# A change to a kernel

A Trainium2 kernel in raw Bass. Each change is traced through the code before it is run; then its result is given, and at the end why.

## The inputs

From the reference program:

~~~python
kernel_name = 'mk_adj_resnorm_d4_adj_256_a24c0c'
~~~

The reference program's inputs, by name, type and shape:

~~~text
x: float32 [4096, 256]
adj: int32 [4096, 4096]
L0_gnn_W: float32 [4, 256, 64]
L0_gnn_a: float32 [4, 128, 1]
L1_gnn_W: float32 [256, 256]
L1_gnn_a1: float32 [64]
L1_gnn_a2: float32 [64]
L2_gnn_W: float32 [256, 256]
L2_gnn_a_src: float32 [256, 1]
L2_gnn_a_dst: float32 [256, 1]
L2_gnn_W_bcdt: float32 [256, 384]
L2_gnn_b_bcdt: float32 [384]
L2_gnn_abp_w: float32 [128, 256]
L2_gnn_abp_b: float32 [256]
L2_gnn_cp_w: float32 [128, 1]
L2_gnn_cp_b: float32 [1]
L2_gnn_W_hz: float32 [256, 1024]
L2_gnn_b_hz: float32 [1024]
L2_gnn_out_w: float32 [512, 256]
L2_gnn_out_b: float32 [256]
L2_gnn_fe1_w: float32 [256, 512]
L2_gnn_fe1_b: float32 [512]
L2_gnn_fe_ln_g: float32 [512]
L2_gnn_fe_ln_b: float32 [512]
L2_gnn_fe2_w: float32 [512, 256]
L2_gnn_fe2_b: float32 [256]
L2_gnn_A: float32 [128]
L2_gnn_D: float32 [1]
L2_gnn_g1_w: float32 [512, 512]
L2_gnn_g1_b: float32 [512]
L2_gnn_g_ln_g: float32 [512]
L2_gnn_g_ln_b: float32 [512]
L2_gnn_g2_w: float32 [512, 256]
L2_gnn_g2_b: float32 [256]
L2_gnn_ln_g: float32 [256]
L2_gnn_ln_b: float32 [256]
L3_gnn_W: float32 [256, 256]
L3_gnn_b: float32 [256]
L3_gnn_a: float32 [256, 1]
~~~

## The kernel

This version passes the check below. Parts that the changes do not touch are left out, as marked.

~~~python
from contextlib import ExitStack
import concourse.bass as bass
from concourse import mybir
ds = bass.ds
ALU = mybir.AluOpType
ACT = mybir.ActivationFunctionType
AX = mybir.AxisListType
RMAX = bass.bass_isa.ReduceOp.max
F32 = mybir.dt.float32
BF16 = mybir.dt.bfloat16
FP8 = mybir.dt.float8e4
U8 = mybir.dt.uint8
U32 = mybir.dt.uint32
I32 = mybir.dt.int32
P = 128
# ... lines 16 to 25 left out
GT = 4
# ... lines 27 to 29 left out
Q = T // BITS
WORDS = GI // 4
ONE = 0x40404040
BIG = 2.0 ** 60
# ... lines 34 to 44 left out
CREDIT = 2
# ... lines 46 to 48 left out
PACKS = 3
PACKING = (T - PACKED_FIRST) // PACKS
def packs_of(at):
    return range(PACKED_FIRST + at * PACKS, PACKED_FIRST + (at + 1) * PACKS) if at < PACKING else ()
def packed_before(at):
    return PACKED_FIRST + min(at, PACKING) * PACKS
# ... lines 55 to 77 left out
        self.sem, self.start, self.local, self.base = sem, 0, 0, 0
# ... lines 79 to 90 left out
def gnn_kernel(nc, A, out, last_layer=3):
    with ExitStack() as ctx:
        def sb(name, shape, dt=F32):
            return ctx.enter_context(nc.sbuf_tensor(name, shape, dt))
        def sem(name):
            return ctx.enter_context(nc.semaphore(name))
        packed = sb("packed", [P, Q, N // 4], U32)
        x = sb("x", [P, T, F])
        hv = sb("hv", [P, T, F + 1])
        h = hv[:, :, 0:F]
        values = sb("values", [P, 2, T, 2 * KW], BF16)
        above = sb("above", [P, 2, Q, GI], FP8)
        rings = sb("rings", [P, CHUNK * 2 * C + 2 * (2 * Q * WORDS)], U32)
        ring = rings[:, CHUNK * 2 * C:].rearrange("p (o s q w) -> p o s q w", o=2, s=2, q=Q)
        edge = rings[:, 0:2 * Q * WORDS].rearrange("p (s q w) -> p s q w", s=2, q=Q)
        pos = ring[:, 0]
        neg = ring[:, 1]
        srow = sb("srow", [P, 2, GI])
        arena = sb("arena", [P, T * F])
        weights = sb("weights", [P, 2, F + 2 * H])
        avec = sb("avec", [P, 2, F])
        bvec = sb("bvec", [P, F])
        scores = sb("scores", [P, 2 * H, T])
        kscores = sb("kscores", [P, H, T])
        kpass = sb("kpass", [P, 2, T])
        emul = sb("emul", [P, 2, H, T])
        cmul = sb("cmul", [P, 2, H, T])
        zrow = sb("zrow", [P, 3, H, T])
        smax = sb("smax", [P, 2, H])
        srcT = sb("srcT", [P, P])
        sums = sb("sums", [P, 2, GT, 2, C])
        quot = sb("quot", [P, 3, GT, C])
        vtmp_pool = sb("vtmp_pool", [P, 2, CHUNK, C])
# ... lines 124 to 131 stand in the diff
        adj_in = arena[:, 0:4096].bitcast(I32).rearrange("p (s n) -> p s n", s=2)
        adj_bf = arena[:, 4096:8192].bitcast(BF16).rearrange("p (t s n) -> p t s n", t=2, s=2)
        packed_bytes = packed[:, :, :].bitcast(U8)
        vroom = values[:, :, :, :].rearrange("p s t c -> p (s t c)").bitcast(F32)
        tiles_room = vroom[:, T * KW:]
        xT = tiles_room[:, 0:QT * F]
        vtmp_dve = tiles_room[:, QT * F:QT * F + CHUNK * 2 * C].rearrange("p (a n c) -> p a n c", a=2, c=C)
        ex = [vroom[:, i * QT * F:(i + 1) * QT * F].rearrange("p (t f) -> p t f", t=QT) for i in range(3)]
        xT = xT.rearrange("p (t k n) -> p t k n", t=QT, k=2)
        class Room:
            def __init__(self, view):
                self.view, self.at = view, 0
            def take(self, *shape):
                n = 1
                for d in shape:
                    n *= d
                piece = self.view[:, self.at:self.at + n]
                self.at += n
                assert self.at <= self.view.shape[1]
                names = "abc"[:len(shape)]
                if len(shape) == 1:
                    return piece
                return piece.rearrange(f"p ({' '.join(names)}) -> p {' '.join(names)}", **dict(zip(names, shape)))
        room = Room(arena[:, :])
        m_fe1, m_fe2 = room.take(2, DI), room.take(4, F)
        m_bdtc, m_abp = room.take(2, 2 * SD + 1), room.take(F)
        m_hz, m_out = room.take(2, 2 * DI), room.take(4, F)
        m_g1 = room.take(4, DI)
# ... lines 160 to 186 left out
        last_room = w2.rearrange("p d n -> p (d n)")
        o_wide = [wide_g, last_room[:, 0:ET * DI].rearrange("p (t c) -> p t c", t=ET)]
        o_T = [wideT, last_room[:, 2 * GI:4 * GI].rearrange("p (b n) -> p b n", b=4)]
        o_tanh = [wide_tanh, last_room[:, 4 * GI:6 * GI].rearrange("p (b n) -> p b n", b=4)]
        o_diff = [diff, x4[:, 0:ET * F].rearrange("p (t f) -> p t f", t=ET)]
        o_base = [base, x4[:, ET * F:2 * ET * F].rearrange("p (t f) -> p t f", t=ET)]
        o_gate = [gate, wide_e[:, 0, :].rearrange("p (t f) -> p t f", t=ET)]
        x3T = [whT, hsT]
        low3 = [henh[:, 0], henh[:, 1]]
        sums3, scores3 = kscores[:, 0, :], kscores[:, 1:2, :]
        ecol = sb("ecol", [P, 64])
        inv2 = sb("inv2", [P, 2, GT])
        b_col, c_neg, c_pos = cmul[:, 0, 0, :], cmul[:, 0, 1, :], cmul[:, 0, 2, :]
        c_abp, c_hz, c_hz_half = ecol[:, 0:2], ecol[:, 2:10], ecol[:, 10:14]
        c_d, c_cp, c_d_twice, c_one = ecol[:, 14:15], ecol[:, 15:16], ecol[:, 28:29], ecol[:, 24:25]
        top_dt, sum_dt, inv_dt, one_c = (ecol[:, i:i + ET] for i in (16, 18, 20, 22))
        ln_full, ln_half = ecol[:, 32:48], ecol[:, 48:64]
        fe_gain, fe_shift, g_gain, g_shift = (ln_half[:, 4 * i:4 * i + 4] for i in range(4))
        bank = [ctx.enter_context(nc.psum_tensor(f"bank{i}", [P, 512], F32)) for i in range(8)]
        ps_a, ps_b, ps_c, ps_d = (bank[i][:, :] for i in (5, 6, 7, 4))
        ps_o1 = [(ps_b, ps_c), (bank[0][:, :], bank[1][:, :])]
        ps_o3 = [(ps_a, ps_c), (bank[0][:, :], bank[1][:, :])]
        ps_o4 = [ps_a, bank[0][:, :]]
        ps_3T, ps_3h = [bank[2][:, :], bank[3][:, :]], [ps_d, ps_b]
        src_dram = [nc.dram_tensor(f"src_dram{l}", [H * T, P], F32)[:, :] for l in range(3)]
        s_x = sem("x_loaded")
        s_w = sem("weights_loaded")
# ... lines 214 to 220 stand in the diff
        s_const = sem("constants_made")
        s_dve = sem("dve_chain")
        s_pool = sem("pool_chain")
        s_elulow = sem("elu_low")
        s_eluadd = sem("elu_added")
        s_eluexp = sem("elu_exp")
        s_var = sem("variance_made")
        s_rstd = sem("rstd_made")
        s_xmade = sem("x_made")
        s_xtps = sem("xt_in_psum")
        s_xt = sem("xt_made")
        s_hps = sem("h_in_psum")
        s_h = sem("h_made")
        s_tanhin = sem("tanh_in_made")
        s_tanh = sem("tanh_made")
        s_srcps = sem("src_in_psum")
        s_src = sem("src_transposed")
        s_srcst = sem("src_stored")
        s_pmax = sem("partition_max")
        s_max = sem("max_made")
        s_shift = sem("shifts_made")
        s_exps = sem("exps_made")
        s_emul = sem("layer3_weights_made")
        s_vfirst = sem("dve_values_made")
        s_vbig, s_vcast, s_vrest = sem("values_multiplied"), sem("values_cast"), sem("values_rest")
        s_vals = sem("values_made")
        s_srow = [sem("srow_loaded0"), sem("srow_loaded1")]
# ... lines 248 to 275 left out
            "gate_in", "gate", "parts", "fused", "var", "rstd", "normed", "x"))
        block = ctx.enter_context(nc.Block())
        SUMS = NG * H + 1
        @block.sync
        def _(sp):
            def load_vector(dst, src):
                sp.dma_start(dst, src.partition_broadcast(P)).then_inc(s_w, 16)
            def load_weights(l):
                if l == 0:
                    for k in range(2):
                        sp.dma_start(weights[:, k, 0:F].rearrange("p (h d) -> p h d", h=H),
                                     A["L0_gnn_W"][:, k * P:(k + 1) * P, :].rearrange("h p d -> p h d"))\
                            .then_inc(s_w, 16)
                    for s in range(2):
                        for hd in range(H):
                            load_vector(avec[:, s, hd * D:(hd + 1) * D], A["L0_gnn_a"][hd, s * D:(s + 1) * D, 0])
                    return
                sp.dma_start(weights[:, :, 0:F], A[f"L{l}_gnn_W"].rearrange("(k p) f -> p k f", p=P))\
                    .then_inc(s_w, 16)
                if l == 1:
                    for s, name in enumerate(("L1_gnn_a1", "L1_gnn_a2")):
                        for hd in range(H):
                            load_vector(avec[:, s, hd * D:(hd + 1) * D], A[name])
                elif l == 2:
                    load_vector(avec[:, 0, :], A["L2_gnn_a_src"][:, 0])
                    load_vector(avec[:, 1, :], A["L2_gnn_a_dst"][:, 0])
                else:
                    load_vector(bvec[:, :], A["L3_gnn_b"])
# ... lines 304 to 310 stand in the diff
                sp.wait_ge(s_src, l + 1)
                sp.dma_start(src_dram[l], srcT[:, :]).then_inc(s_srcst, 16)
                sp.wait_ge(s_srcst, 16 * (l + 1))
                flat = src_dram[l].rearrange("a b -> (a b)")
                def load(slot, grp):
                    sp.dma_start(srow[:, slot, :], flat[ds(grp * GI, GI)].partition_broadcast(P))\
                        .then_inc(s_srow[slot], 16)
                def load_next(gg, slot):
                    sp.wait_ge(s_above, (gg * 2 + (l * H * NG + slot - 1)) * BITS)
                    load(slot, gg * 2 + slot)
                if l == 2:
                    load(0, 0)
                    load(1, 1)
                    for g in range(2, NG):
                        sp.wait_ge(E.relu, (g - 1) * (BITS * Q))
                        load(g % 2, g)
                    return
                load(0, 0)
                load(1, NG * FRONT[1][0] + FRONT[1][1] if l == 0 else 1)
                first = 1
                if l == 0:
                    for at in range(1, len(FRONT) - 1):
                        for t in packs_of(at - 1):
                            if t > PACKED_FIRST:
                                load_adj(t)
                        p, g = FRONT[at + 1]
                        sp.wait_ge(s_above, at * BITS)
                        load((at + 1) % 2, p * NG + g)
                    first = len(FRONT) // 2
                load_weights(l + 1)
                with sp.Fori(first, H * NG // 2) as gg:
                    for slot in range(2):
                        load_next(gg, slot)
            def e_matrices():
                sp.wait_ge(s_packed, T + CREDIT)
                bcdt = A["L2_gnn_W_bcdt"].rearrange("(k p) f -> p k f", p=P)
                sp.dma_start(m_bdtc[:, :, 0:SD], bcdt[:, :, 0:SD]).then_inc(E.weights, 16)
                sp.dma_start(m_bdtc[:, :, SD:2 * SD], bcdt[:, :, 2 * SD:3 * SD]).then_inc(E.weights, 16)
                for name, m in (("fe1_w", m_fe1), ("W_hz", m_hz), ("fe2_w", m_fe2), ("out_w", m_out),
                                ("g1_w", m_g1)):
                    sp.dma_start(m, A[f"L2_gnn_{name}"].rearrange("(k p) f -> p k f", p=P)).then_inc(E.weights, 16)
                sp.dma_start(m_abp, A["L2_gnn_abp_w"]).then_inc(E.weights, 16)
            def e_rows():
                sp.wait_ge(s_unit, (H + H - 1) * UNITS + CREDIT)
                sp.dma_start(m_g2, A["L2_gnn_g2_w"].rearrange("(k p) f -> p k f", p=P)).then_inc(E.weights, 16)
                sp.dma_start(w_c, A["L2_gnn_W_bcdt"].rearrange("(k p) f -> p k f", p=P)[:, :, SD:2 * SD])\
                    .then_inc(E.rows, 16)
                for dst, src in ((row_A, A["L2_gnn_A"]), (row_cp, A["L2_gnn_cp_w"][:, 0]),
# ... lines 359 to 364 left out
                    sp.dma_start(dst, src.partition_broadcast(P)).then_inc(E.rows, 16)
                for name, c in (("abp_b", c_abp), ("b_hz", c_hz), ("fe_ln_g", ln_full[:, 0:4]),
                                ("fe_ln_b", ln_full[:, 4:8]), ("g_ln_g", ln_full[:, 8:12]),
                                ("g_ln_b", ln_full[:, 12:16])):
                    sp.dma_start(c, A[f"L2_gnn_{name}"].rearrange("(c p) -> p c", p=P),
                                 allow_slow_non_contiguous=True).then_inc(E.rows, 16)
            sp.dma_start(x[:, :, :], A["x"].rearrange("(t p) f -> p t f", p=P)).then_inc(s_x, 16)
# ... lines 372 to 374 left out
            for l in range(4):
# ... lines 376 to 379 left out
                if l == 2:
                    sp.wait_ge(s_h, T * 3 + 1)
# ... lines 382 to 384 left out
                if l == 2:
                    sp.wait_ge(s_exps, 3)
                    sp.dma_start(row["ln_b"], A["L2_gnn_ln_b"].partition_broadcast(P)).then_inc(E.last_row, 16)
                    score_rows(2)
                    sp.wait_ge(E.uT, 4 * EG)
# ... lines 390 to 392 left out
            with sp.Fori(0, QUADS) as q:
                sp.wait_ge(s_xmade, q * QT + (T * NORMS[4] + QT))
                sp.dma_start(out[ds(q * (QT * P), QT * P), :].rearrange("(t p) f -> p t f", p=P),
                             x[:, ds(q * QT, QT), :]).then_inc(s_out, 16)
            sp.wait_ge(s_out, 16 * QUADS)
# ... lines 398 to 401 left out
            factor, hd = (emul[:, kind, p:p + 1], p) if l < 3 else (emul[:, 0, 1:2], 2 * p + kind)
            e = factor[:, :, ds(j0, n)].rearrange("p a n -> p n a")
            part = [values[:, slot, ds(j0, n), kind * KW + i * C:kind * KW + (i + 1) * C] for i in range(PARTS)]
            eng.tensor_copy(big[:, :, D:C], e)
            eng.tensor_tensor(big[:, :, 0:D], h[:, ds(j0, n), hd * D:(hd + 1) * D],
                              e.to_broadcast([P, n, D]), ALU.mult).then_inc(chain.sem, 1)
            eng.wait_ge(chain.sem, chain.next())
            eng.nop(nofuse=True)
            eng.tensor_copy(part[0], big).then_inc(chain.sem, 1)
            eng.wait_ge(chain.sem, chain.next())
            eng.nop(nofuse=True)
            eng.tensor_tensor(rest, big, part[0], ALU.subtract).then_inc(chain.sem, 1)
            eng.wait_ge(chain.sem, chain.next())
            eng.nop(nofuse=True)
            eng.tensor_copy(part[1], rest).then_inc(chain.sem, 1)
            eng.wait_ge(chain.sem, chain.next())
            eng.nop(nofuse=True)
            return eng.tensor_tensor(part[2], rest, part[1], ALU.subtract)
        VALUE_LINKS = 4
        def first_tiles(l, u):
            out = []
            for kind, vtmp in enumerate((vtmp_dve, vtmp_pool)):
                j = slice(u * CHUNK, (u + 1) * CHUNK)
                factor, hd = (emul[:, kind, 0:1, j], 0) if l < 3 else (emul[:, 0, 1:2, j], kind)
                part = [values[:, 0, j, kind * KW + i * C:kind * KW + (i + 1) * C] for i in range(PARTS)]
                out.append((vtmp, factor.rearrange("p a n -> p n a"), h[:, j, hd * D:(hd + 1) * D], part))
            return out
        @block.gpsimd
# ... lines 430 to 435 stand in the diff
            pool.wait_ge(s_pool, chain.next())
            pool.affine_select(out=ident[:, :], in_=ident[:, :], compare_op=ALU.not_equal, fill=1.0,
                               base=0, pattern=[[-1, P]], channel_multiplier=1).then_inc(s_pool, 1)
            pool.wait_ge(s_pool, chain.next())
            pool.memset(minus_half, -0.5).then_inc(s_pool, 1)
            pool.wait_ge(s_pool, chain.next())
            for k in range(BITS):
                last = pool.tensor_scalar(powers[:, k, :], ident[:, :], float(2 ** k), None, ALU.mult)
            last.then_inc(s_const, 1)
            chain.settle()
            def make_rstd(l, q, st=lnst):
                pool.wait_ge(s_var, q + (NORMS[l] * QUADS + 1))
                pool.nop(nofuse=True)
                pool.tensor_scalar(st[:, :, 8:9], st[:, :, 7:8], EPS, None, ALU.add).then_inc(s_pool, 1)
                pool.wait_ge(s_pool, chain.next())
                pool.tensor_tensor(st[:, :, 9:10], st[:, :, 8:9],
                                   minus_half.unsqueeze(2).to_broadcast([P, QT, 1]), ALU.pow)\
                    .then_inc(s_rstd, 1)
            def rstd_of_quads(l):
                for q in range(1, QUADS):
                    make_rstd(l, q, lnst2[:, q % 2])
                chain.settle()
            def global_max(l):
                n = H if l < 2 else 1
                pool.wait_ge(s_pmax, l + 1)
                pool.partition_all_reduce(smax[:, 1, 0:n], smax[:, 0, 0:n], P, RMAX).then_inc(s_max, 1)
            def quotient(l, p, g, par, at=None):
                at = p * NG + g if at is None else at
                pool.wait_ge(s_quot, at + (TURN[l] * H * NG + CREDIT))
# ... lines 465 to 502 left out
            def front():
# ... lines 504 to 508 left out
                pool.wait_ge(s_unit, (NG + 1) * BITS + CREDIT)
# ... lines 510 to 516 left out
            def attention(l):
# ... lines 518 to 522 left out
                for p in range(2 if l == 0 else 0, PASSES[l] - (l == 3)):
# ... lines 524 to 535 left out
                    pool.wait_ge(s_unit, p * UNITS + (CREDIT + TURN[l] * H * UNITS))
# ... lines 537 to 648 left out
        def _(act):
# ... lines 650 to 659 left out
            def elu_exp(q):
                act.wait_ge(s_quot, H * NG - NG + CREDIT + q + 1)
                if q >= 3:
                    act.wait_ge(s_eluadd, q - 2)
                act.activation(ex[q % 3], h[:, q * QT:(q + 1) * QT, :], ACT.Relu, scale=-1.0).then_inc(s_elulow, 1)
                act.wait_ge(s_elulow, q + 1)
                act.activation(ex[q % 3], ex[q % 3], ACT.Exp, scale=-1.0).then_inc(s_eluexp, 1)
            def stats(l):
# ... lines 668 to 672 left out
                if l == 2:
                    act.activation(b_col, emul[:, 0, 0, :], ACT.Exp)
                    act.activation(emul[:, 1, 0, :], emul[:, 0, 0, :], ACT.Exp, scale=SLOPES[2]).then_inc(s_exps, 1)
                elif l < 3:
                    act.activation(e[:, 1], e[:, 0], ACT.Exp, scale=SLOPES[l])
                    act.activation(e[:, 0], e[:, 0], ACT.Exp)
                    act.activation(c, c, ACT.Exp).then_inc(s_exps, 1)
                else:
                    act.activation(emul[:, 0, 0, :], emul[:, 0, 0, :], ACT.Exp).then_inc(s_exps, 1)
            def first_cast(l, u, i):
                for kind, (vtmp, _, _, part) in enumerate(first_tiles(l, u)):
                    act.wait_ge((s_vbig, s_vrest)[i], first_values_before(l) + 2 * u + kind + 1)
                    act.activation(part[i], vtmp[:, i], ACT.Copy).then_inc(s_vcast, 1)
                    yield
            def group(l, p, gg, par, first=False, at=None):
                if at is None:
                    sides, rows = gg * (2 * BITS) + (p * UNITS + par * BITS), gg * 16 + p * (NG // 2) * 16
                else:
                    sides, rows = at * BITS, at // 2 * 16
                def above_of(k, qs):
                    if qs[0] == 0:
                        act.wait_ge(s_sides, sides + (l * H * UNITS + k - 1 + CREDIT))
                        if not first:
                            act.nop(nofuse=True)
                    for q in qs:
                        last = act.activation(above[:, k % 2, q, :], srow[:, par, :], ACT.Relu, scale=BIG,
                                              bias=kpass[:, p % 2, k * Q + q:k * Q + q + 1], saturate=False)
                    if qs[-1] == Q - 1:
                        last.then_inc(s_above, 1)
                def row_there():
                    act.wait_ge(s_srow[par], rows + (l * H * NG // 2 + 1) * 16)
                if not first:
                    row_there()
# ... lines 706 to 711 stand in the diff
                    if k > 0:
                        above_of(k, range(Q))
                    next(one)
                    if k > 0:
                        above_of(k + 1, (0,))
                    next(one)
                    if k > 0:
                        above_of(k + 1, (1,))
                    next(two)
                    next(two)
                    if k > 0:
                        above_of(k + 1, (2, 3))
                    else:
# ... lines 725 to 730 stand in the diff
            def attention(l):
                scores_of(l, 0)
                if l == 0:
                    scores_of(0, 1)
                    for at, (p, g) in enumerate(FRONT):
                        group(0, p, None, at % 2, first=(at == 0), at=at)
                else:
                    for par in range(2):
                        group(l, 0, 0, par, first=(par == 0))
                    with act.Fori(1, NG // 2) as gg:
                        for par in range(2):
                            group(l, 0, gg, par)
                for p in range(1, H):
                    if l > 0 or p > 1:
                        scores_of(l, p)
                    with act.Fori(1 if l == 0 and p == 1 else 0, NG // 2) as gg:
                        for par in range(2):
                            group(l, p, gg, par)
            def first_casts3():
                for u in range(BITS // 2):
                    for i in range(2):
                        for _ in first_cast(3, u, i):
                            pass
            def row_exp(g):
                act.wait_ge(E.shifted, g + 1)
                act.activation(srow[:, g % 2, :], srow[:, g % 2, :], ACT.Exp, scale=B2 / 2).then_inc(E.rowexp, 1)
            def relu(m):
# ... lines 758 to 764 left out
                act.activation(w2[:, m % DEPTH, :], srow[:, g % 2, :], ACT.Relu, scale=b_col[:, jt:jt + 1],
                               bias=c_neg[:, jt:jt + 1]).then_inc(E.relu, 1)
# ... lines 767 to 778 left out
            def dense2():
                act.wait_ge(E.ready, 1)
                def gates(i, b):
# ... lines 782 to 785 left out
                    act.activation(uT[:, b, :], ps[:, 0:EI], ACT.Identity, bias=c_hz[:, b:b + 1])
                    act.activation(z_part[:, b % 2, :], ps[:, EI:2 * EI], ACT.Identity, bias=c_hz[:, 4 + b:5 + b])
                    act.activation(z_tanh[:, b % 2, :], ps[:, EI:2 * EI], ACT.Tanh, scale=0.5,
                                   bias=c_hz_half[:, b:b + 1]).then_inc(E.z, 1)
                def linear(half, ps, gain, shift, lin, tanh, made):
                    for b in (2 * half, 2 * half + 1):
                        src = ps[:, (b % 2) * EI:(b % 2 + 1) * EI]
                        act.activation(lin[:, b, :], src, ACT.Identity, scale=gain[:, b:b + 1],
                                       bias=shift[:, b:b + 1])
                        last = act.activation(tanh[:, b, :], src, ACT.Tanh, scale=gain[:, b:b + 1],
                                              bias=shift[:, b:b + 1])
                    last.then_inc(made, 1)
                def scale_rows(g):
                    act.wait_ge(E.inv, g + 1)
                    for it in range(GT):
                        tile = attn[:, g % 2, it, 0:F]
                        last = act.activation(tile, tile, ACT.Copy, scale=inv2[:, g % 2, it:it + 1])
# ... lines 803 to 814 left out
                def gate_tanh(j):
                    tile = o_gate[j // (EG - 1)]
                    act.wait_ge(E.gate_in, j + 1)
                    act.activation(tile, tile, ACT.Tanh, scale=0.5).then_inc(E.gate, 1)
# ... lines 819 to 834 left out
                for i in range(EG):
                    old, j, g = 2 <= i, i - 2, i // 2
                    for slot in range(SLOTS):
# ... lines 838 to 847 left out
                        if slot == 4:
                            for t in range(ET):
                                act.wait_ge(E.top, i * ET + t + 1)
                                act.activation(dt_exp[:, t, :], bdt[:, t, SD:2 * SD], ACT.Exp,
                                               bias=top_dt[:, t:t + 1], accum_out=sum_dt[:, t:t + 1])\
# ... lines 853 to 879 left out
                        if slot == 15:
                            if i % 2 == 1:
                                copy_bank(g, 2)
                            for b in (2, 3):
                                gates(i, b)
                copy_bank(NG - 1, GT - 1)
                scale_rows(NG - 1)
                copy_xT(0)
                copy_xT(1)
                comb(EG - 2)
                comb(EG - 1)
                copy_h(0)
                tanh3(0)
                act.wait_ge(E.e_silu, EG * 2)
                g_linear(EG - 2)
                copy_h(1)
                copy_xT(2)
                copy_xT(3)
                tanh3(1)
                gate_tanh(EG - 2)
                g_linear(EG - 1)
                for r in (2, 3):
                    copy_h(r)
                    tanh3(r)
                    copy_xT(r + 2)
                gate_tanh(EG - 1)
                for r in range(4, EG):
                    copy_h(r)
                    if r + 2 < EG:
                        copy_xT(r + 2)
                    tanh3(r)
            for l in range(last_layer + 1):
                if l == 3:
                    dense2()
                if l == 1:
                    for q in range(3):
# ... lines 916 to 921 stand in the diff
                        copy_quad_h(l, q)
                stats(l)
                if l < 2:
                    attention(l)
                elif l == 3:
                    first_casts3()
            if last_layer == 2:
                dense2()
            if last_layer == 0:
                for q in range(QUADS):
                    elu_exp(q)
        @block.tensor
        def _(pe):
            def dense(l, q):
                for half in range(2):
                    for i in (2 * half, 2 * half + 1):
                        if l > 0:
                            pe.wait_ge(s_xmade, q * QT + (NORMS[l] * T + i + 1))
                        for k in range(2):
                            last = pe.transpose(bank[half][:, (i % 2 * 2 + k) * P:(i % 2 * 2 + k + 1) * P],
                                                x[:, q * QT + i, k * P:(k + 1) * P], ident[:, :])
                    last.then_inc(s_xtps, 1)
                pe.wait_ge(s_h, q * QT + (l * T + 1))
                width = F + 2 * H
                for i in range(QT):
                    pe.wait_ge(s_xt, q * 2 + (l * 2 * QUADS + i // 2 + 1))
                    for k in range(2):
                        last = pe.matmul(bank[2 + i][:, 0:width], xT[:, i, k, :], weights[:, k, 0:width],
# ... lines 950 to 956 stand in the diff
                        last = pe.matmul(bank[b][:, q * P:(q + 1) * P], adj_bf[:, t % 2, half, j * P:(j + 1) * P],
                                         powers[:, k, :], start=(k == 0 and q == 0),
                                         stop=(k == BITS - 1 and q == Q - 1), skip_group_check=True)
                last.then_inc(s_packmm, 1)
            def pack(t):
                pe.wait_ge(s_packed, t + 1)
                for half in range(2):
                    pack_half(t, half, 6 + t % 2)
            def src_rows(l):
                pe.wait_ge(s_h, T * (l + 1) + 1)
                pe.transpose(bank[4][:, 0:P], scores[:, 0:H, :].rearrange("p h t -> p (h t)"), ident[:, :])\
                    .then_inc(s_srcps, 1)
            def group(l, slot, par, at, packs=(), first=False):
                for k in range(BITS):
                    if first and k % 2 == 0:
                        pe.wait_ge(s_vfirst, first_values_before(l) + k + 2)
                    pe.wait_ge(s_sides, at * BITS + (TURN[l] * H * UNITS + k + 1 + CREDIT))
                    pe.nop(nofuse=True)
                    for q in range(Q):
                        v = values[:, slot, k * Q + q, :]
                        start, final = (k == 0 and q == 0), (k == BITS - 1 and q == Q - 1)
                        for it in range(GT):
                            acc = bank[GT * par + it]
                            rows = slice(it * P, (it + 1) * P)
                            if l < 3:
                                pe.matmul(acc[:, 0:KW], pos[:, k % 2, q, :].bitcast(FP8)[:, rows], v[:, 0:KW],
                                          start=start, stop=final, skip_group_check=True)
                                last = pe.matmul(acc[:, KW:2 * KW], neg[:, k % 2, q, :].bitcast(FP8)[:, rows],
# ... lines 985 to 989 left out
                    if 1 <= k <= 2 * len(packs):
                        n, half = divmod(k - 1, 2)
                        if half == 0:
                            if at == 0:
                                pe.wait_ge(s_src, 1)
                                pe.wait_ge(s_packed, PACKED_FIRST + CREDIT)
                            else:
                                pe.wait_ge(s_banksum, PACKS * (at - 1) + n + 1)
# ... lines 998 to 1011 left out
            def attention(l):
                if l == 0:
                    for at, (p, g) in enumerate(FRONT):
# ... lines 1015 to 1017 left out
                        if at > 0:
                            pe.wait_ge(s_packed, packed_before(at) + CREDIT)
                        group(0, p, at % 2, at, packs_of(at), first=(at == 0))
# ... lines 1021 to 1214 left out
            pe.wait_ge(s_const, 2)
            pe.wait_ge(s_x, 16)
            for i, signal in enumerate((s_unit, s_unit, s_packmm, s_packmm, s_xtps)):
# ... lines 1218 to 1220 left out
                    dense2()
                if l < 3:
                    pe.wait_ge(s_wfix, l + 1)
                    for q in range(QUADS):
                        dense(l, q)
                        if l == 0:
                            pack(q)
                if l < 3:
                    src_rows(l)
                if l != 2:
                    attention(l)
            if last_layer == 2:
                dense2()
        @block.vector
        def _(dve):
            chain = Chain(s_dve)
            def fold_weights(l, n):
                k, side = divmod(n, 2)
                col = F + side * H
                dve.wait_ge(s_w, loaded_weights[l])
                if n > 0:
                    dve.wait_ge(s_fold, 7 * l + 2 * n)
                dve.tensor_tensor(prod, weights[:, k, 0:F], avec[:, side, :], ALU.mult).then_inc(s_fold, 1)
                dve.wait_ge(s_fold, 7 * l + 2 * n + 1)
                if l < 2:
                    last = dve.tensor_reduce(weights[:, k, col:col + H], prod.rearrange("p (h d) -> p h d", h=H),
                                             AX.X, ALU.add)
# ... lines 1248 to 1259 stand in the diff
                                bank[b][:, :].rearrange("p (q n) -> p q n", q=Q)).then_inc(s_packed, 1)
            def add_to_x(l, q):
                xq, hq = (m[:, q * QT:(q + 1) * QT, :] for m in (x, h))
                dve.wait_ge(s_quot, l * H * NG - NG + CREDIT + q + 1)
                if l == 1:
                    dve.wait_ge(s_eluexp, q + 1)
                    dve.scalar_tensor_tensor(out=ex[q % 3], in0=ex[q % 3], scalar=-1.0, in1=hq, op0=ALU.add,
                                             op1=ALU.max).then_inc(s_dve, 1)
                    dve.wait_ge(s_dve, chain.next())
                    dve.tensor_tensor(xq, xq, ex[q % 3], ALU.add).then_inc(s_eluadd, 1)
                    dve.wait_ge(s_eluadd, q + 1)
                else:
                    dve.tensor_tensor(xq, xq, hq, ALU.add).then_inc(s_dve, 1)
                    dve.wait_ge(s_dve, chain.next())
            def quad_stats(l, q):
                st = lnst2[:, q % 2]
                for i in range(QT):
                    last = dve.bn_stats(st[:, i, 0:6], x[:, q * QT + i, :])
                last.then_inc(s_dve, 1)
                dve.wait_ge(s_dve, chain.next())
                for i in range(QT):
                    last = dve.bn_aggr(st[:, i, 6:8], st[:, i, 0:6])
                last.then_inc(s_var, 1)
            def normalize(l, q):
                st = lnst2[:, q % 2]
                dve.wait_ge(s_rstd, q + (NORMS[l] * QUADS + 1))
                for i in range(QT):
# ... lines 1287 to 1372 left out
            def stats(l):
# ... lines 1374 to 1400 left out
                dve.tensor_scalar(kscores[:, :, :], dst, BIG, None, ALU.mult).then_inc(s_shift, 1)
# ... lines 1402 to 1406 left out
            def banks_ready(l, count):
                dve.wait_ge(s_unit, count * BITS + (TURN[l] * H * UNITS + CREDIT))
                dve.wait_ge(s_quot, count + (TURN[l] * H * NG + CREDIT - 2))
# ... lines 1410 to 1415 left out
            def output_norm(q, k):
                xq, hq = (m[:, ds(q * QT, QT), :] for m in (x, h))
                if k == 2:
                    dve.wait_ge(s_quot, q + (2 * H * NG + (PASSES[3] - 1) * NG + 1 + CREDIT))
# ... lines 1420 to 1438 left out
            def group(l, g, gg, par, banks_before, norm=None, first=False, front=None, fold=None):
                if norm is None:
# ... lines 1441 to 1443 left out
                for k in range(BITS):
# ... lines 1445 to 1447 left out
                    if front is None:
# ... lines 1449 to 1451 left out
                    if front is not None and g > 0 and packs_of(g - 1) and k == 0:
                        store_packed(packs_of(g - 1)[PACKS - 1], GT * par + PACKS - 1)
                        dve.wait_ge(s_packed, packed_before(g) + CREDIT)
# ... lines 1455 to 1458 left out
                    if l == 3:
                        dve.wait_ge(s_unit, unit - 1 + CREDIT)
                        dve.tensor_scalar(edge[:, r], words, shift[0], ONE, shift[1], ALU.bitwise_and)\
                            .then_inc(s_sides, 1)
                        if first and k % 2 == 0:
                            first_rests(l, k // 2)
                        if first and k % 2 == 1:
                            first_lasts(l, k // 2)
                    else:
                        dve.tensor_scalar(edge[:, r], words, shift[0], ONE, shift[1], ALU.bitwise_and)\
                            .then_inc(s_dve, 1)
                        if first and k % 2 == 0:
                            first_rests(l, k // 2)
                        dve.wait_ge(s_dve, chain.next())
                        dve.wait_ge(s_above, unit + 1)
                        dve.wait_ge(s_unit, unit - 1 + CREDIT)
                        dve.tensor_tensor(pos[:, r], edge[:, r], above[:, r].bitcast(U32), ALU.bitwise_and)\
                            .then_inc(s_dve, 1)
                        if first and k % 2 == 0:
                            first_lasts(l, k // 2)
                        dve.wait_ge(s_dve, chain.next())
                        dve.tensor_tensor(neg[:, r], edge[:, r], pos[:, r], ALU.bitwise_xor).then_inc(s_sides, 1)
                    if 1 <= k <= GT and banks_before is not None:
                        if k == 1:
                            banks_ready(l, g)
                        summed = sum_parts(l, banks_before, 1 - par, k - 1)
                        if k == GT:
                            summed.then_inc(s_sums, 1)
# ... lines 1487 to 1494 stand in the diff
                        fold_weights(fold, k - GT)
                    if norm is not None:
                        output_norm(norm, k)
            def one_pass(l, p, first=0):
                with dve.Fori(first, NG // 2) as gg:
                    for par in range(2):
                        group(l, p * NG + gg * 2 + par, gg, par, 1 - par)
            def attention(l):
                if l == 0:
                    for at, (p, g) in enumerate(FRONT):
                        group(0, at, None, at % 2, 1 - at % 2 if at else None, first=(at == 0), front=g,
                              fold=1 if at == len(FRONT) - 1 else None)
                    one_pass(0, 1, 1)
                    with dve.Fori(2, H) as p:
                        one_pass(0, p)
                    chain.leave(H * NG)
                    return
                group(l, 0, 0, 0, None, first=True)
                group(l, 1, 0, 1, 0, fold=2 if l == 1 else None)
                one_pass(l, 0, 1)
                if l < 3:
                    with dve.Fori(1, H) as p:
                        one_pass(l, p)
                    chain.leave(H * NG)
                    return
                last_pass = (PASSES[3] - 1) * NG
                for par in range(2):
# ... lines 1522 to 1531 left out
            def dense2():
# ... lines 1533 to 1538 left out
                def wide_in(n, ps_made, ps, tile, bias, added, st, signal):
                    dve.wait_ge(ps_made, n + 1)
                    dve.tensor_tensor(tile, ps, row[bias], ALU.add).then_inc(added, 1)
# ... lines 1542 to 1730 left out
                tanh_scores(5)
                x_norm(EG - 2)
                tanh_in(6)
                fused_norm(EG - 1)
                tanh_scores(6)
                for r in (7, 8):
                    tanh_in(r)
                    tanh_scores(r)
                x_stats(EG - 1)
                tanh_in(9)
                x_norm(EG - 1)
                tanh_scores(9)
                for r in range(10, EG):
                    tanh_in(r)
                    tanh_scores(r)
                chain.settle()
            for i, signal in enumerate((s_sides, s_sides, s_h, s_packed, s_packed)):
                dve.memset(credits[:, 3 + i:4 + i], 0.0).then_inc(signal, 1)
            for it in range(GT):
                dve.memset(bank[it][:, :], 0.0)
                last = dve.memset(bank[GT + it][:, :], 0.0)
            last.then_inc(s_const, 1)
            dve.memset(credits[:, 2:3], 0.0).then_inc(s_sums, 1)
            for l in range(last_layer + 1):
                if l == 3:
                    dense2()
                if l == 0:
                    for n in range(4):
# ... lines 1759 to 1766 stand in the diff
                    between(l)
                if l == 2:
                    stats2()
                else:
                    stats(l)
                    attention(l)
            if last_layer == 2:
                dense2()
            if last_layer < 2:
                between(last_layer + 1)
def kernel(**inputs):
    import numpy as _np
    import concourse.bacc as _bacc
    from concourse import mybir as _mybir
    from concourse.bass_utils import run_bass_kernel_spmd as _run
    nc = _bacc.Bacc("TRN2", target_bir_lowering=False, num_devices=1)
    arrays, args = {}, {}
    for name, a in inputs.items():
        a = _np.ascontiguousarray(a)
        arrays[f"in_{name}_dram"] = a
        args[name] = nc.dram_tensor(f"in_{name}_dram", a.shape, _mybir.dt.from_np(a.dtype),
                                    kind="ExternalInput").ap()
    out = nc.dram_tensor("out_0_dram", (N, F), F32, kind="ExternalOutput").ap()
    gnn_kernel(nc, args, out)
    r = _run(nc, [arrays], core_ids=[0])
    return r.results[0]["out_0_dram"]
~~~

## The check

Each version is built for the chip and then run in the instruction-level simulator with its race detector on. The run must end, and the outputs must be finite and agree with the reference within bounds. A version can fail by a data race, a semaphore race, a deadlock, NaN or inf, wrong values, a read of memory that it has not written, or a refusal by the build. The simulator fills memory that was never written with NaN and refuses most reads of bytes that still belong to an earlier tile.

## Change 1, to the kernel above

~~~diff
--- before.py
+++ after.py
@@ -124,8 +124,9 @@
         prod = zrow[:, :, :, :].rearrange("p a h t -> p (a h t)")[:, 0:F]
         lnst2 = sb("lnst", [P, 2, QT, 16])
         lnst = lnst2[:, 0]
-        exponents = sb("exponents", [P, 1 + GT])
+        exponents = sb("exponents", [P, 2 + GT])
         minus_half, minus_one = exponents[:, 0:1], exponents[:, 1:1 + GT].unsqueeze(2)
+        minus_big = exponents[:, 1 + GT:2 + GT]
         credits = sb("credits", [P, 16])
         ident = sb("ident", [P, P])
         powers = sb("powers", [P, BITS, P], BF16)
@@ -214,7 +215,7 @@
         s_wfix = sem("weights_fixed")
         s_fold = sem("weights_times_a")
         s_adj = [sem("adj_loaded0"), sem("adj_loaded1")]
-        s_adjbf = sem("adj_is_bf16")
+        s_adjbf = [sem("adj_is_bf16_0"), sem("adj_is_bf16_1")]
         s_packmm = sem("pack_matmul")
         s_packed = sem("packed_stored")
         s_banksum = sem("bank_summed")
@@ -304,7 +305,7 @@
             def load_adj(t):
                 for half in range(2):
                     if t > 0:
-                        sp.wait_ge(s_adjbf, t * 2 + (half - 1))
+                        sp.wait_ge(s_adjbf[half], t)
                     sp.dma_start(adj_in[:, half, :], A["adj"][ds(t * P, P), half * 2048:(half + 1) * 2048])\
                         .then_inc(s_adj[half], 16)
             def score_rows(l):
@@ -430,6 +431,7 @@
         def _(pool):
             chain = Chain(s_pool)
             pool.memset(exponents[:, 1:1 + GT], -1.0)
+            pool.memset(minus_big, -BIG / 2)
             for i, signal in enumerate((s_quot, s_quot)):
                 pool.memset(credits[:, 12 + i:13 + i], 0.0).then_inc(signal, 1)
             pool.memset(ident[:, :], 0.0).then_inc(s_pool, 1)
@@ -706,6 +708,8 @@
                     act.nop(nofuse=True)
                     for k in range(BITS):
                         above_of(k, range(Q))
+                        if at is not None and k in range(1, 2 * len(packs_of(at)), 2):
+                            convert(packs_of(at)[k // 2])
                     return
                 for k in range(0, BITS, 2):
                     one, two = (first_cast(l, k // 2, i) for i in range(2))
@@ -725,6 +729,14 @@
                         row_there()
                         above_of(k, range(Q))
                         above_of(k + 1, range(Q))
+                    if at is not None and k < 2 * len(packs_of(at)):
+                        convert(packs_of(at)[k // 2])
+            def convert(t):
+                act.wait_ge(s_adj[1], (t + 1) * 16)
+                if t >= 2:
+                    act.wait_ge(s_packmm, t * 2 - 2 + CREDIT)
+                act.activation(adj_bf[:, t % 2, 1, :], adj_in[:, 1, :], ACT.Sigmoid, scale=BIG,
+                               bias=minus_big).then_inc(s_adjbf[1], 1)
             def scores_of(l, p):
                 act.activation(kpass[:, p % 2, :], kscores[:, p, :], ACT.Copy).then_inc(s_kpass, 1)
                 act.wait_ge(s_kpass, p + (l * H + 1))
@@ -916,6 +928,8 @@
                         elu_exp(q)
                 if l < 3:
                     for q in range(QUADS):
+                        if l == 0:
+                            convert(q)
                         copy_quad_xT(l, q)
                         if l == 1 and q + 3 < QUADS:
                             elu_exp(q + 3)
@@ -950,7 +964,7 @@
                                          start=(k == 0), stop=(k == 1))
                     last.then_inc(s_hps, 1)
             def pack_half(t, half, b):
-                pe.wait_ge(s_adjbf, t * 2 + half + 1)
+                pe.wait_ge(s_adjbf[half], t + 1)
                 for k in range(half * (BITS // 2), (half + 1) * (BITS // 2)):
                     for q in range(Q):
                         j = k * Q + q - half * (T // 2)
@@ -1248,12 +1262,12 @@
                 else:
                     last = dve.tensor_reduce(weights[:, k, col:col + 1], prod, AX.X, ALU.add)
                 last.then_inc(s_fold if n < 3 else s_wfix, 1)
-            def convert(t, half):
-                dve.wait_ge(s_adj[half], (t + 1) * 16)
+            def convert(t):
+                dve.wait_ge(s_adj[0], (t + 1) * 16)
                 if t >= 2:
-                    dve.wait_ge(s_packmm, t * 2 + half - 3 + CREDIT)
-                dve.tensor_scalar(adj_bf[:, t % 2, half, :], adj_in[:, half, :], 0, None, ALU.is_gt)\
-                    .then_inc(s_adjbf, 1)
+                    dve.wait_ge(s_packmm, t * 2 - 3 + CREDIT)
+                dve.tensor_scalar(adj_bf[:, t % 2, 0, :], adj_in[:, 0, :], 0, None, ALU.is_gt)\
+                    .then_inc(s_adjbf[0], 1)
             def store_packed(t, b):
                 dve.wait_ge(s_packmm, t * 2 + (2 + CREDIT))
                 dve.tensor_copy(packed_bytes[:, :, t * P:(t + 1) * P],
@@ -1487,8 +1501,8 @@
                         elif front is not None and packs_of(g):
                             summed.then_inc(s_banksum, 1)
                     if front is not None and packs_of(g):
-                        if k < 2 * PACKS:
-                            convert(packs_of(g)[k // 2], k % 2)
+                        if k in range(0, 2 * PACKS, 2):
+                            convert(packs_of(g)[k // 2])
                         if k in (4, 6):
                             store_packed(packs_of(g)[k // 2 - 2], GT * (1 - par) + k // 2 - 2)
                     if fold is not None and k >= GT:
@@ -1759,8 +1773,7 @@
                         fold_weights(0, n)
                     for t in range(PACKED_FIRST + 1):
                         if t < PACKED_FIRST:
-                            for half in range(2):
-                                convert(t, half)
+                            convert(t)
                         if t > 0:
                             store_packed(t - 1, 6 + (t - 1) % 2)
                 elif l < 3:
~~~

### Trace

1. Hunks in order.
- H1: `exponents` grows to `[P, 2 + GT]` = 6 columns; new view `minus_big` = column 5.
- H2: `s_adjbf` becomes two semaphores, one per half.
- H3: `load_adj` waits `s_adjbf[half] >= t`.
- H4: Pool adds `memset(minus_big, -BIG / 2)`.
- H5: ScalarE `group`, non-first path, calls `convert` at odd k.
- H6: ScalarE `group`, first path, calls `convert` at even k; new ScalarE `convert` reads `adj_in[:, 1]` and `minus_big`, writes `adj_bf[:, t % 2, 1]`, waits `s_adj[1]` and `s_packmm`, increments `s_adjbf[1]`.
- H7: ScalarE calls `convert(q)` in the layer-0 dense loop.
- H8: `pack_half` waits `s_adjbf[half] >= t + 1`.
- H9: VectorE `convert` keeps half 0 only.
- H10, H11: the VectorE call sites drop half 1.

2. Split semaphore counts. Each `s_adjbf[half]` now has one incrementing engine, one step per tile. `load_adj(1)` waits for value 1, which means tile 0's half was read out of `adj_in`; the last tile waits T-1. The old wait `t * 2 + (half - 1)` named the same instruction. `pack_half(0, 1, 6)` waits value 1, the conversion of tile 0. No wait can be met by a different increment.

3. Slot reuse of `adj_bf`. `s_packmm` carries 2 credits and 2 increments per tile. ScalarE at t = 2 waits 2·2 − 2 + 2 = 4, which is reached after `pack_half(0, 1)`, the last reader of `adj_bf[:, 0, 1]`. At t = 9 it waits 18, tile 7 half 1. VectorE at t = 2 waits 3, tile 0 half 0. Both equal the old formula `t * 2 + half - 3 + CREDIT`.

4. Tile coverage on ScalarE. The PE runs `pack(q)` for q in `range(QUADS)` and VectorE converts t < `PACKED_FIRST`, so the passing code needs the two ranges to match; ScalarE's `convert(q)` covers the same range. The definitions of both constants are left out. With halves of 2048 columns, T = 32 and `PACKING` = (32 − `PACKED_FIRST`) // 3. First path, at = 0: k = 0, 2, 4 are below 6 and give packs 0, 1, 2. Non-first path: k = 1, 3, 5 give k // 2 = 0, 1, 2. Every tile is converted once, in rising order.

5. Who writes `minus_big` before its first read? The writer is `pool.memset(minus_big, -BIG / 2)`, which has no increment of its own. Later Pool lines increment `s_quot`, `s_pool` and, after `powers`, `s_const`. The first reader is ScalarE's `convert(0)`, placed before `copy_quad_xT(0, 0)`. Its only wait is `act.wait_ge(s_adj[1], 16)`; `t >= 2` is false, so `s_packmm` is skipped.

6. What precedes `convert(0)` on ScalarE? The printed loop runs `for l in range(last_layer + 1)`, then `if l == 3`, `if l == 1`, `if l < 3`, `for q`, `if l == 0: convert(q)`. At l = 0, q = 0 none of the earlier branches is taken, so `convert(0)` is the first instruction of the loop. Between the function definitions and the loop, the lines `tanh3(r)` and `for l in range(...)` are adjacent: no `s_const` wait stands there. Lines 650 to 659, at the head of the ScalarE block, are left out; in the printed code they sit before `def elu_exp`.

7. Does `s_adj[1]` carry Pool's order? It is incremented by the DMA in `load_adj(0)`, and for t = 0 that function takes no wait. The printed SP line before it is the load of `x`, also without a wait. Lines 372 to 374 are left out. No printed SP line waits on `s_const`, `s_pool` or `s_quot` before the first adjacency load. The printed `s_const` consumer is `pe.wait_ge(s_const, 2)`. In the old code ScalarE reached Pool's constants only through the PE, because `copy_quad_xT` follows `s_xtps`. The new call stands ahead of that path.

8. The Trainium skill, in "Trainium Architecture — The Big Picture", states that engines run in parallel and synchronize only through semaphores. So on the printed lines Pool's write of `exponents[:, 5]` and ScalarE's bias read in `convert(0)` are unordered. In time, the memset is Pool's second instruction, while the read waits for a 1 MiB DMA (128 × 2048 × 4 bytes), so the bytes are very likely written first. The fault then shows as a missing ordering edge, not as an unwritten read. From `convert(1)` on, the wait inside `copy_quad_xT(0, 0)` gives a chain through the PE and `s_const`, but the first read has already happened.

9. Deadlock in the dense phase? ScalarE `convert(q)` needs `load_adj(q)` half 1, which needs `convert(q − 1)` on both engines, and for q ≥ 2 `pack(q − 2)`. The PE runs `dense(0, q − 2)` and `pack(q − 2)` on ScalarE work of trip q − 2, already issued. `pack(q)` needs `s_packed >= q + 1`, from `store_packed(q − 2)`. The chains followed here lead back to earlier trips, and no cycle was found here.

10. Deadlock in the front phase? Take at = 1 and packs a, b, c. SP loads them in its trip at = 2... corrected: its trip `at` loads `packs_of(at - 1)`, so trip 2 loads the packs of group 1 after waiting `s_above >= BITS` in trip 1. ScalarE `convert(a)` at k = 1 needs that load, and `s_packmm` of tile a − 2, packed in PE group 0 at k = 3, 4. `convert(c)` at k = 5 needs tile a half 1, packed at PE k = 2, which needs `s_sides` of unit 2 and `above_of(2)`, issued earlier. The next `srow` load follows the three adjacency loads, and ScalarE converts all three before its next `row_there()`. In group 0 the conversions come after `above_of(k + 1, ...)`, ahead of the PE's needs. No cycle appears on the printed lines.

11. Values and operands. The argument is x·2^60 − 2^59: −2^59 for 0 and negative entries, at least +2^59 for entries of 1 or more. Sigmoid saturates to 0 and 1, matching `is_gt`. The bias is a `[P, 1]` fp32 SBUF pointer, a legal form. On an int32 input to an activation, the Trainium skill does not say; "ScalarE activation tables: per-element evaluation and per-set limits" names bf16 and fp32 only. That leaves a smaller chance of refusal or of overflow inside the simulated sigmoid. `exponents` grows by 4 bytes per partition, with one more semaphore.

12. Weighing. The counts close and no cycle was found. The strongest finding is the read of `minus_big` in `convert(0)`, with no printed semaphore path from Pool's memset, present on every schedule and met at ScalarE's first activation. The int32 operand is a weaker doubt. The race detector is expected to report that pair as a data race.

Verdict before the run: it fails with a data race (chance of passing: 27 in 100).

### Result

The version failed with a data race.

~~~text
RaceCondition: Single-core race (core 0)
READ(exponents) without proper synchronization with prior op WRITE(exponents) which is Pool instruction #6, but this READ is only synchronized with Pool instructions through #4.
Prior Instruction I-371 :  PL Memset out=[dt.float32@exponents_set+5:[[6, 128], [1, 1]]] mode=Const constant=3707764736 
Current Instruction I-4640 : ACT Activation wait:S[adj_loaded1]>=16 out=[dt.bfloat16@arena_set+10240:[[16384, 128], [1, 2048]]] in=[dt.int32@arena_set+2048:[[8192, 128], [1, 2048]], dt.float32@exponents_set+5:[[6, 128], [1, 1]], 1152921504606847000, 0] func=ActivationFunctionType.Sigmoid  update:S[adj_is_bf16_1]++1
~~~

## Trying a fix

Step 8 found this fault. The WRITE, Pool instruction #6 with `exponents_set+5`, is the `minus_big` memset; the READ, I-4640, is `convert(0)`, whose only wait is `adj_loaded1` >= 16. Pool is ordered for it only through #4. The repair needs an `s_const` wait before that read.

~~~diff
--- before.py
+++ after.py
@@ -733,4 +733,6 @@
                         convert(packs_of(at)[k // 2])
             def convert(t):
+                if t == 0:
+                    act.wait_ge(s_const, 2)
                 act.wait_ge(s_adj[1], (t + 1) * 16)
                 if t >= 2:
~~~

Pool's `s_const` increment follows the memset in its queue, and VectorE's follows its bank memsets; neither producer waits on ScalarE, so count 2 is reached without a cycle, as for the PE. Later conversions inherit the order from ScalarE's queue. What remains is the risk of a second fault: the int32 input to Sigmoid, the saturated values, or the left-out packing lines. The counts of the split semaphores close, so a pass is likely. Chance of passing: 82 in 100.

The patched version passed the check.

The pass confirms that `act.wait_ge(s_const, 2)` under `if t == 0:` closes the reported race, and that the int32 input and the Sigmoid pass; nothing was run on a chip. The patch cures the fault and keeps the whole change. The first conversion now also waits for `powers` and VectorE's bank memsets. The try's "needs an `s_const` wait" is too strict: the same wait before ScalarE's layer loop, or an increment put on the memset itself and waited for by ScalarE before the read, would order the pair too.

## Why change 1 failed

The rule is the one that step 8 takes from the Trainium skill, "Trainium Architecture — The Big Picture": engines synchronize only through semaphores. The printed `s_const` increments are Pool's and VectorE's, so 1 could be met by VectorE alone, while 2 includes Pool's.

Before the change no such pair existed, since the constant and its reader are both new. On a chip nothing ordered them either: the memset likely finishes before the 1 MiB load, but a stale bias could corrupt half of adjacency tile 0 (not run).

The trace in hindsight. Steps 5 to 8 decided it. Step 11 is false in "−2^59 for 0 and negative entries": only 0 gives −2^59, and −1 gives −3·2^59. Step 8's "Pool's second instruction" holds only for the printed block; the message counts the memset as Pool instruction #6. Steps 4, 6, 7 and 8 rested on left-out lines: the `QUADS` and `PACKED_FIRST` definitions, the head of the ScalarE block, the first `load_adj` call and the body of `copy_quad_xT`. The message settles that no earlier wait covers the memset. The patched version keeps the int32 input and the Sigmoid, so neither the build nor the simulator objects to them, and it ran to its end without a deadlock. The chip's behaviour on that operand is not run.

To carry over. When work moves to another engine and reads a constant from memory, find the first instruction that reads it and check that one of its waits, or an earlier wait on the same engine, traces back to the write of the constant. A DMA semaphore on the data operand covers it only if that DMA was itself ordered after the write.
